# Cross attention, self attention, expert routing, mLSTM, quantised projection with residuals

A Trainium2 kernel in raw Bass, and a series of changes to it. Each change is traced through the code, then its result is given.

The kernel takes 4096 tokens as 32 tiles of 128 rows and gives each engine its own program in one block. `pipeline` calls a list of steps per iteration, each on tile i minus its lag: an unrolled head, a `Fori` loop over pairs, and a tail of `last` iterations that runs only the lagged steps. In attention the vector engine normalises, masks values, subtracts row maxima and adds the result back; Pool computes `rstd` and the block-diagonal `kbd`; the tensor engine does all matrix products and transposes; the scalar engine copies PSUM to SBUF and takes exponentials. Many SBUF buffers have two slots chosen by `par`, while `ps_a` and `ps_v` are single buffers that `project`, `transpose_y` and `out_project` take in turn. Order between engines comes only from semaphore counts, offset per stage by `ATT`, `TB` and `UPD`.

## The inputs

The reference program's inputs, by name, type and shape:

~~~text
x: float32 [64, 64, 128]
ctx_1024: float32 [64, 64, 128]
g_xattn: float32 [2]
g_ffn: float32 [2]
L0_xattn_Wq: float32 [128, 128]
L0_xattn_Wk: float32 [128, 128]
L0_xattn_Wv: float32 [128, 128]
L0_xattn_Wo: float32 [128, 128]
L0_ffn_ln1_w: float32 [2, 128]
L0_ffn_ln1_b: float32 [2, 128]
L0_ffn_ln2_w: float32 [2, 128]
L0_ffn_ln2_b: float32 [2, 128]
L0_ffn_wq: float32 [2, 128, 128]
L0_ffn_wk: float32 [2, 128, 128]
L0_ffn_wv: float32 [2, 128, 128]
L0_ffn_wo: float32 [2, 128, 128]
L0_ffn_bq: float32 [2, 128]
L0_ffn_bk: float32 [2, 128]
L0_ffn_bv: float32 [2, 128]
L0_ffn_bo: float32 [2, 128]
L0_ffn_gate_w: float32 [2, 128, 8]
L0_ffn_gate_b: float32 [2, 8]
L0_ffn_e_w1: float32 [2, 8, 128, 512]
L0_ffn_e_b1: float32 [2, 8, 512]
L0_ffn_e_w2: float32 [2, 8, 512, 128]
L0_ffn_e_b2: float32 [2, 8, 128]
L1_xattn_Wi_w: float32 [8, 384]
L1_xattn_Wi_b: float32 [8]
L1_xattn_Wf_w: float32 [8, 384]
L1_xattn_Wf_b: float32 [8]
L1_xattn_gn_w: float32 [128]
L1_xattn_gn_b: float32 [128]
L1_ffn_weight_int8: int8 [128, 128]
L1_ffn_weight_scale: float32 [128, 1]
L1_ffn_bias: float32 [128]
~~~

## The kernel

This version passes the check below. Parts that the changes do not touch are left out, as marked.

~~~python
from contextlib import ExitStack
import concourse.bass as bass
from concourse import mybir
P = 128
NSEQ, SEQ, D = 64, 64, 128
TOK = NSEQ * SEQ
NT = TOK // P
SPT = P // SEQ
HEADS, HD = 16, 8
MH, MHD = 8, 16
NE, DFF = 8, 512
CH = DFF // P
BLK = 512
NB = TOK // BLK
SUB = BLK // P
LAYERS = 2
EPS = 1e-5
NEG = -1e30
MAGIC = 12582912.0
ROW0_PAIRS = 3.0
F32 = mybir.dt.float32
BF16 = mybir.dt.bfloat16
# ... lines 23 to 25 left out
ALU = mybir.AluOpType
ACT = mybir.ActivationFunctionType
AXX = mybir.AxisListType.X
def seen(eng, sem, value):
    if isinstance(value, int) and value <= 0:
        return
    eng.wait_ge(sem, value)
def capped(value, most):
    return min(value, most) if isinstance(value, int) else value
def arrived(t, par, each):
    return (t - par) * (each // 2) + each
def pipeline(eng, steps, n=NT):
    last = max(lag for lag, _ in steps)
    head = (last + 2) // 2 * 2
    for i in range(head):
        for lag, fn in steps:
            if i - lag >= 0:
                fn(i - lag, (i - lag) % 2)
    with eng.Fori(head // 2, n // 2, 1) as pair:
        i0 = pair * 2
        for u in range(2):
            for lag, fn in steps:
                fn(i0 + (u - lag), (u - lag) % 2)
    for i in range(n, n + last):
        for lag, fn in steps:
            if i - lag < n:
                fn(i - lag, (i - lag) % 2)
def build(nc, A, out):
    with ExitStack() as ctx:
        def sb(name, shape, dt=F32):
            return ctx.enter_context(nc.sbuf_tensor(name, shape, dt))
        def psum(name, cols):
            return ctx.enter_context(nc.psum_tensor(name, [P, cols], F32))
        def sem(name):
            return ctx.enter_context(nc.semaphore(name))
        def tile(buf, t):
            return buf[:, bass.ds(t * P, P)]
# ... lines 63 to 190 left out
        S = {n: sem(n) for n in names.split()}
# ... lines 192 to 195 left out
        ATT = {"x": 0, 0: NT, 1: 2 * NT, "m": 3 * NT}
        TB = {"x": 0, 0: NT, "p0": 2 * NT, 1: 3 * NT, "p1": 4 * NT, "m": 5 * NT}
        UPD = {"x": 0, 0: NT, 1: 2 * NT, "add": 3 * NT, "m": 3 * NT + 1}
# ... lines 199 to 202 left out
        CONSTS = []
        block = ctx.enter_context(nc.Block())
        ROUTE_EXP = 12
        ROUTE_LINKS = (ROUTE_EXP + 5, ROUTE_EXP + 6)
        B2_LINKS = 7 + SUB
        GN_LINKS = 11
        def ROUTE_AT(l, k):
            return sum(ROUTE_LINKS[:l]) + k
        q8ps = ps_x[:, :].bitcast(BF16)[:, 0:P]
        def vec(kind, l):
            c = 2 * kind + l
            return vec_t[:, c:c + 1]
        def b1col(l, e, c):
            k = 14 + (l * NE + e) * CH + c
            return vec_t[:, k:k + 1]
# ... lines 218 to 246 left out
        N_WLOADS = len(small_loads)
        @block.sync
        def _(sp):
            sp.dma_start(x_res[:, :].rearrange("p (t d) -> p t d", d=D), x_v).then_inc(S["x_loaded"], 16)
            for dst, src in small_loads[:N_WLOADS // 2]:
                sp.dma_start(dst, src).then_inc(S["weights_loaded"], 16)
            def ctx_load(base):
                def fn(t, par):
                    if base:
                        seen(sp, S["vb16_ready"], t - 1)
                    else:
                        seen(sp, S["ctx_used"], t - 1)
                    sp.dma_start(ctx_in[:, par, :], ctx_v[bass.ds(t, 1), :, :].rearrange("a p d -> p (a d)")
                                 ).then_inc(ctx_loaded[par], 16)
                    if base:
                        for g in range(2):
                            sp.dma_start(ctx_dup[g * SEQ:(g + 1) * SEQ, par, :, :],
                                         ctxd_v[bass.ds(t, 1), :, :, :].rearrange("a i s d -> i (a s) d")
                                         ).then_inc(dup_loaded[par], 16)
# ... lines 266 to 280 left out
            def store(t, par):
                sp.wait_ge(S["o3_ready"], t + 1)
                sp.dma_start(out_v[bass.ds(t, 1), :, :].rearrange("a p d -> p (a d)"), o3[:, par, :]
                             ).then_inc(out_stored[par], 16)
# ... lines 285 to 288 left out
        def _(pool):
            n = [0]
            def fresh(ins):
                n[0] += 1
                ins.then_inc(S["pool_const"], 1)
                pool.wait_ge(S["pool_const"], n[0])
            def select(ap, pattern, base, mult, cmp=ALU.is_ge, fill=0.0):
                fresh(pool.affine_select(out=ap, in_=ap, compare_op=cmp, fill=fill, base=base,
                                         pattern=pattern, channel_multiplier=mult))
# ... lines 298 to 344 left out
            CONSTS.append(n[0])
            def rstd_step(base):
                def fn(t, par):
                    pool.wait_ge(S["vare_ready"], base + t + 1)
                    pool.tensor_tensor(rstd[:, par:par + 1], vare[:, par:par + 1], mhalf[:, 0:1], ALU.pow
                                       ).then_inc(S["rstd_ready"], 1)
                return fn
            def kbd_step(base):
                def fn(t, par):
                    pool.wait_ge(S["qk_ready"], base + t + 1)
                    seen(pool, S["scores_ready"], base + t - 1)
                    pool.tensor_tensor(kbd[:, par, :, :], kts[:, par:par + 1, :].to_broadcast([P, 8, P]),
                                       kmask[:, :, :], ALU.mult).then_inc(S["kbd_ready"], 1)
                return fn
            def ht_step(base):
                def fn(t, par):
                    pool.wait_ge(S["xts_ready"], TB[base] + t + 1)
                    pool.tensor_copy(tile(h_t, t), xts[:, par, :]).then_inc(S["ht_stored"], 1)
                return fn
            pipeline(pool, [(0, rstd_step(CROSS)), (1, kbd_step(ATT["x"]))])
            pipeline(pool, [(0, rstd_step(NORM0))])
            for l in range(LAYERS):
                pipeline(pool, [(0, rstd_step((SELF0, SELF1)[l])), (1, kbd_step(ATT[l]))])
                if l:
                    pool.wait_ge(S["yexp_ready"], NB * NE)
                pipeline(pool, [(0, rstd_step((PRE0, PRE1)[l])), (1, ht_step(f"p{l}"))])
            def kbd16_step(t, par):
                pool.wait_ge(S["xts_ready"], TB["m"] + t + 1)
                seen(pool, S["scores_ready"], ATT["m"] + t - 1)
                pool.tensor_tensor(kbd[:, par, 0:4, :], cts[:, par:par + 1, :].to_broadcast([P, 4, P]),
                                   kmask4[:, :, :], ALU.mult).then_inc(S["kbd_ready"], 1)
            def vbd16_step(t, par):
                pool.wait_ge(dup_loaded[par], arrived(t, par, 32))
                seen(pool, S["o_ready"], ATT["m"] + t - 1)
                pool.tensor_tensor(vbd16[:, par, :, :, 0:MHD].rearrange("p s h d -> p (s h) d"),
                                   ctx_dup[:, par, :, :].rearrange("p s (h d) -> p (s h) d", d=MHD),
                                   vmask16[:, :, :], ALU.mult).then_inc(S["vb16_ready"], 1)
            def adiag_step(t, par):
                pool.wait_ge(S["avec_ready"], t + 1)
                seen(pool, S["a_ready"], t - 1)
                pool.tensor_tensor(adiag[:, par, :, :], avec[:, par, :].unsqueeze(2).to_broadcast([P, MH, SEQ]),
                                   delta[:, :, :], ALU.mult).then_inc(S["adiag_ready"], 1)
            def grstd_step(t, par):
                pool.wait_ge(S["gve_ready"], t + 1)
                pool.tensor_tensor(grstd[:, par, :], gve[:, par, :], mhalf[:, 0:MH], ALU.pow
                                   ).then_inc(S["grstd_ready"], 1)
            def ybias_step(t, par):
                pool.wait_ge(S["yn_ready"], t + 1)
                seen(pool, S["x_updated"], UPD["m"] + t - 1)
                pool.tensor_tensor(ysq[:, par, :], yn[:, par, :], rowb[:, R_GNB:R_GNB + D], ALU.add
                                   ).then_inc(S["yb_ready"], 1)
            pipeline(pool, [(0, rstd_step(MLSTM)), (2, adiag_step), (1, kbd16_step), (2, vbd16_step),
                            (4, grstd_step), (4, ybias_step)])
            pipeline(pool, [(0, rstd_step(NORM1))])
            def o2_step(t, par):
                pool.wait_ge(S["o1_ready"], t + 1)
                seen(pool, S["o3_ready"], t - 1)
                pool.tensor_tensor(o2[:, par, :], o1[:, par, :], rowb[:, R_B1:R_B1 + D], ALU.add
                                   ).then_inc(S["o2_ready"], 1)
            pipeline(pool, [(0, o2_step)])
        @block.scalar
        def _(act):
            for dst, src in small_loads[N_WLOADS // 2:]:
                act.dma_start(dst, src).then_inc(S["weights_loaded"], 16)
            k = [0]
            def copied(dst, src):
                k[0] += 1
                act.wait_ge(S["setup_t"], k[0])
                nc.scalar.copy(dst, src).then_inc(S["setup_copied"], 1)
            copied(wx[:, :, :].rearrange("p a d -> p (a d)"), ps_s[:, 0:4 * D])
            copied(vec_t[:, :], ps_t[:, 0:78])
# ... lines 416 to 420 left out
            nc.scalar.activation(tg[:, :], rowb[:, R_G:R_G + 4], ACT.Tanh).then_inc(S["setup_copied"], 1)
            def evac_t(base, l, vk, both):
                def fn(t, par):
                    act.wait_ge(S["xt_ready"], TB[base] + t + 1)
                    if base in ("x", 0, 1):
                        seen(act, S["proj_ready"], ATT[base] + t - 1)
                    elif base == "m":
                        seen(act, S["scores_ready"], ATT["m"] + t - 1)
                        seen(act, S["gates_ps"], t - 1)
                        seen(act, S["kbd_ready"], ATT["m"] + t - 1)
                    else:
                        seen(act, S["ht_stored"], int(base[1]) * NT + t - 1)
                        if base == "p0":
                            seen(act, S["logits_ps"], t - 1)
                    if vk is None:
                        i = nc.scalar.copy(xts[:, par, :], ps_x[:, 0:P])
                    else:
                        i = nc.scalar.activation(xts[:, par, :], ps_x[:, 0:P], ACT.Identity,
                                                 bias=vec(vk + 1, l), scale=vec(vk, l))
                    if both:
                        i = nc.scalar.copy(cts[:, par, :], ps_x[:, P:2 * P])
                    i.then_inc(S["xts_ready"], 1)
                return fn
            def evac_qk(base, l):
                def fn(t, par):
                    act.wait_ge(S["proj_ready"], ATT[base] + t + 1)
                    seen(act, S["scores_ready"], ATT[base] + t - 1)
                    seen(act, S["kbd_ready"], ATT[base] + t - 1)
                    if l is None:
                        nc.scalar.copy(qts[:, par, :], ps_a[:, 0:P])
                        i = nc.scalar.copy(kts[:, par, :], ps_a[:, P:2 * P])
                    else:
                        nc.scalar.activation(qts[:, par, :], ps_a[:, 0:P], ACT.Identity, bias=vec(4, l))
                        i = nc.scalar.activation(kts[:, par, :], ps_a[:, P:2 * P], ACT.Identity, bias=vec(5, l))
                    i.then_inc(S["qk_ready"], 1)
                return fn
            def exp_step(base):
                def fn(t, par):
                    act.wait_ge(S["shifted_ready"], ATT[base] + t + 1)
                    seen(act, S["pt_ready"], ATT[base] + t - 1)
                    nc.scalar.activation(probs[:, par, :], shifted[:, par, :], ACT.Exp, scale=HD ** -0.5
                                         ).then_inc(S["probs_ready"], 1)
                return fn
            def evac_pt(base, width):
                def fn(t, par):
                    act.wait_ge(S["pt_ready"], ATT[base] + t + 1)
                    seen(act, S["o_ready"], ATT[base] + t - 1)
                    nc.scalar.copy(probs_t[:, par, 0:width], ps_t[:, 0:width]).then_inc(S["pts_ready"], 1)
                return fn
            def evac_yt(base, l):
                def fn(t, par):
                    act.wait_ge(S["yt_ready"], ATT[base] + t + 1)
                    seen(act, S["outp_ready"], ATT[base] + t - 1)
                    if l is None:
                        i = nc.scalar.copy(yts[:, par, :], ps_a[:, 0:P])
                    else:
                        i = nc.scalar.activation(yts[:, par, :], ps_a[:, 0:P], ACT.Identity, bias=vec(6, l))
                    i.then_inc(S["yts_ready"], 1)
                return fn
            def attention(base, l):
                pipeline(act, [(3, evac_pt(base, 1024)), (1, evac_t(base, l, None if l is None else 0, l is None)),
                               (1, evac_qk(base, l)), (2, exp_step(base)), (3, evac_yt(base, l))])
            def gelu_block(l):
                def fn(b, par):
                    for e in range(NE):
                        for c in range(CH):
                            k = c + 1 + e * CH
                            act.wait_ge(S["hid_ready"], l * NB * NE * CH + b * (NE * CH) + k)
                            if c == 0:
                                seen(act, S["yexp_ready"], l * NB * NE + b * NE + (e - 1))
                            nc.scalar.activation(gel[:, e % 2, c, :], (ps_s, ps_t)[c // 2][:, (c % 2) * BLK:(c % 2 + 1) * BLK],
                                                 ACT.Gelu, bias=b1col(l, e, c)).then_inc(S["gelu_ready"], 1)
                return fn
            attention("x", None)
            for l in range(LAYERS):
                attention(l, l)
                pipeline(act, [(1, evac_t(f"p{l}", l, 2, False))])
                act.wait_ge(S["route_link"], ROUTE_AT(l, ROUTE_EXP))
                nr = (P, NSEQ)[l]
                nt = (NT, 1)[l]
# ... lines 501 to 505 left out
            def gate_exp(t, par):
                act.wait_ge(S["nabs_ready"], t + 1)
                nc.scalar.activation(gexp[:, par, :], gtmp[:, par, :], ACT.Exp).then_inc(S["gexp_ready"], 1)
                act.wait_ge(S["gexp_ready"], t + 1)
                nc.scalar.activation(gln[:, par, :], gexp[:, par, :], ACT.Ln, bias=1.0).then_inc(S["gln_ready"], 1)
            def decay_exp(t, par):
                act.wait_ge(S["shifted_ready"], ATT["m"] + t + 1)
                seen(act, S["ctil_ready"], t - 1)
                nc.scalar.activation(probs[:, par, 0:512], shifted[:, par, 0:512], ACT.Exp).then_inc(S["d_ready"], 1)
                act.wait_ge(S["negmd_ready"], t + 1)
                seen(act, S["yn_ready"], t - 1)
                nc.scalar.activation(emd[:, par, :], negmd[:, par, :], ACT.Exp).then_inc(S["emd_ready"], 1)
            pipeline(act, [(4, evac_pt("m", 512)), (1, evac_t("m", None, None, True)), (2, gate_exp), (3, decay_exp)])
            act.wait_ge(S["amrow_ps"], 1)
            nc.scalar.copy(amrow[:, :], ps_a[0:1, 0:P]).then_inc(S["amrow_done"], 1)
            def evac_q8(t, par):
                act.wait_ge(S["q8t_ps"], t + 1)
                seen(act, S["acc8_ready"], t - 1)
                nc.scalar.copy(q8t[:, par, :], q8ps[:, :]).then_inc(S["q8t_ready"], 1)
            pipeline(act, [(1, evac_q8)])
        @block.tensor
        def _(pe):
            pe.wait_ge(S["pool_const"], CONSTS[0])
            pe.wait_ge(S["weights_loaded"], 16 * N_WLOADS)
            def mm(o, a, b, start=True, stop=True):
                return nc.tensor.matmul(o, a, b, start=start, stop=stop, skip_group_check=True)
            for k in range(4):
                i = nc.tensor.transpose(ps_s[:, k * D:(k + 1) * D], wraw[:, k, :], ident[:, :])
            i.then_inc(S["setup_t"], 1)
            nc.tensor.transpose(ps_t[:, 0:78], vecs[:, :], ident[0:78, 0:78]).then_inc(S["setup_t"], 1)
            for k in range(3):
                i = nc.tensor.transpose(ps_o[:, k * 16:(k + 1) * 16], wg_raw[:, k, :], ident[0:16, 0:16])
            i.then_inc(S["setup_t"], 1)
            mm(ps_a[:, 0:512], ones_row[:, :], rows[:, 0:512]).then_inc(S["setup_t"], 1)
            mm(ps_v[:, 0:12], ones_row[:, :], rows[:, 512:524]).then_inc(S["setup_t"], 1)
            pe.wait_ge(S["dve_setup"], 1)
            nc.tensor.transpose(ps_x[:, 0:P], w8f[:, :], ident[:, :]).then_inc(S["setup_t"], 1)
            pe.wait_ge(S["setup_copied"], 7)
            def ctx_transpose(base, before):
                def fn(t, par):
                    seen(pe, S["xts_ready"], TB[base] + t)
                    pe.wait_ge(ctx_loaded[par], (8 * NT if base == "m" else 0) + arrived(t, par, 16))
                    if not isinstance(t, int):
                        before(t)
                    nc.tensor.transpose(ps_x[:, P:2 * P], ctx_in[:, par, :], ident[:, :]).then_inc(S["ctx_used"], 1)
                return fn
            def transposes(base, nbase):
                def fn(t, par):
                    pe.wait_ge(S["xn_ready"], nbase + t + 1)
                    seen(pe, S["xts_ready"], TB[base] + t)
                    nc.tensor.transpose(ps_x[:, 0:P], xn[:, par, :], ident[:, :]).then_inc(S["xt_ready"], 1)
                return fn
            def project(base, l):
                w = (lambda k: wx[:, k, :]) if l is None else (lambda k: wself[:, l, k, :])
                def fn(t, par):
                    kv = cts if l is None else xts
                    pe.wait_ge(S["xts_ready"], TB[base] + t + 1)
                    seen(pe, S["yts_ready"], ATT[base] + t - 2)
                    seen(pe, S["qk_ready"], ATT[base] + t)
                    mm(ps_a[:, 0:P], w(0), xts[:, par, :])
                    mm(ps_a[:, P:2 * P], w(1), kv[:, par, :])
                    seen(pe, S["x_updated"], UPD[base] + t - 2)
                    seen(pe, S["vbd_ready"], ATT[base] + t)
                    for s in range(SPT):
                        for g in range(2):
                            i = mm(ps_v[g * SEQ:(g + 1) * SEQ, s * D:(s + 1) * D],
                                   kv[:, par, s * SEQ:(s + 1) * SEQ], w(2))
                    i.then_inc(S["proj_ready"], 1)
                return fn
            def scores_need(base, t):
                pe.wait_ge(S["qk_ready"], ATT[base] + t + 1)
                pe.wait_ge(S["kbd_ready"], ATT[base] + t + 1)
                seen(pe, S["shifted_ready"], ATT[base] + t)
            def scores(base, masked):
                def fn(t, par):
                    if masked or isinstance(t, int):
                        scores_need(base, t)
                    if masked:
                        for r in range(2):
                            mm(ps_s3[:, r, :], identb[:, :], causal[:, :, :].rearrange("p a b -> p (a b)"),
                               True, False)
                    for s in range(SPT):
                        for r in range(2):
                            i = mm(ps_s3[s * 64:(s + 1) * 64, r, :],
                                   qts[r * 64:(r + 1) * 64, par, s * SEQ:(s + 1) * SEQ],
                                   kbd[r * 64:(r + 1) * 64, par, :, s * SEQ:(s + 1) * SEQ], not masked, True)
                    i.then_inc(S["scores_ready"], 1)
                return fn
            def transpose_probs(base, n, src):
                def fn(t, par):
                    if base == "m":
                        pe.wait_ge(S["ctil_ready"], t + 1)
                    else:
                        pe.wait_ge(S["probs_ready"], ATT[base] + t + 1)
                    seen(pe, S["pts_ready"], ATT[base] + t)
                    for j in range(n):
                        i = nc.tensor.transpose(ps_t[:, j * P:(j + 1) * P], src[:, par, j * P:(j + 1) * P], ident[:, :])
                    i.then_inc(S["pt_ready"], 1)
                return fn
            def weigh(base, buf, nh, hd):
                def fn(t, par):
                    pe.wait_ge(S["pts_ready"], ATT[base] + t + 1)
                    if base == "m":
                        pe.wait_ge(S["vb16_ready"], t + 1)
                        seen(pe, S["y_ready"], ATT[base] + t)
                    else:
                        pe.wait_ge(S["vbd_ready"], ATT[base] + t + 1)
                        seen(pe, S["y_ready"], ATT[base] + t)
                    o = ps_o[:, 0:SPT * nh * (hd + 1)].rearrange("p (s n) -> p s n", s=SPT)
                    for j in range(nh // 2):
                        a = 2 * j * (hd + 1)
                        i = mm(o[:, :, a:a + 2 * (hd + 1)], probs_t[:, par, j * P:(j + 1) * P],
                               buf[:, par, :, 2 * j:2 * j + 2, :].rearrange("p s h d -> p s (h d)"))
                    i.then_inc(S["o_ready"], 1)
                return fn
            def transpose_y(base):
                def fn(t, par):
                    pe.wait_ge(S["y_ready"], ATT[base] + t + 1)
                    pe.wait_ge(S["qk_ready"], ATT[base] + capped(t + 3, NT))
                    nc.tensor.transpose(ps_a[:, 0:P], y[:, par, :], ident[:, :]).then_inc(S["yt_ready"], 1)
                return fn
            def out_project(base, l):
                def fn(t, par):
                    pe.wait_ge(S["yts_ready"], ATT[base] + t + 1)
                    pe.wait_ge(S["vbd_ready"], ATT[base] + capped(t + 3, NT))
                    if l is None:
                        i = mm(ps_v[:, 0:D], yts[:, par, :], wx[:, 3, :])
                    else:
                        mm(ps_v[:, 0:D], yts[:, par, :], wself[:, l, 3, :], True, False)
                        i = mm(ps_v[:, 0:D], ones_row[:, :], rows[:, R_BO + l * D:R_BO + (l + 1) * D], False, True)
                    i.then_inc(S["outp_ready"], 1)
                return fn
            def attention(base, l, nbase):
                early = [] if l is not None else [(1, ctx_transpose(base, lambda t: scores_need(base, t - 1)))]
                pipeline(pe, early + [(2, scores(base, l is not None)), (1, transposes(base, nbase)),
                              (3, weigh(base, vbd, HEADS, HD)), (1, project(base, l)),
                              (2, transpose_probs(base, HEADS // 2, probs)), (3, transpose_y(base)),
                              (3, out_project(base, l))])
            def logits_step(t, par):
                pe.wait_ge(S["xts_ready"], TB["p0"] + t + 1)
                seen(pe, S["logits_sb"], t)
                mm(ps_a[:, 0:NE], xts[:, par, :], gatew[:, 0, :], True, False)
                mm(ps_a[:, 0:NE], ones_row[:, :], rows[:, R_GB0:R_GB0 + NE], False, True
                   ).then_inc(S["logits_ps"], 1)
            def expert_block(l):
                def hidden(b, e):
                    for c in range(CH):
                        seen(pe, S["gelu_ready"], l * NB * NE * CH + b * (NE * CH) + (e - 1) * CH + c + 1)
                        mm((ps_s, ps_t)[c // 2][:, (c % 2) * BLK:(c % 2 + 1) * BLK], w1[:, e, c * P:(c + 1) * P],
                           h_t[:, bass.ds(b * BLK, BLK)]).then_inc(S["hid_ready"], 1)
                def second(b, e):
                    bank = (ps_o, ps_v)[e % 2]
                    seen(pe, S["acc_ready"], l * NB * NE + b * NE + (e - 1))
                    mm(bank[:, :], ones3[:, :], b2rows[:, e, :, :].rearrange("p s d -> p (s d)"), True, False)
                    for c in range(CH):
                        pe.wait_ge(S["gelu_ready"], l * NB * NE * CH + b * (NE * CH) + e * CH + c + 1)
                        for s in range(SUB):
                            i = mm(bank[:, s * D:(s + 1) * D], gel[:, e % 2, c, s * P:(s + 1) * P],
                                   w2[:, e, c, :], False, c == CH - 1)
                    i.then_inc(S["yexp_ready"], 1)
                def fn(b, par):
                    hidden(b, 0)
                    for e in range(NE):
                        if e + 1 < NE:
                            hidden(b, e + 1)
                        second(b, e)
                return fn
            attention("x", None, CROSS)
            for l in range(LAYERS):
                attention(l, l, (SELF0, SELF1)[l])
# ... lines 676 to 679 left out
                if l == 1:
                    pe.wait_ge(S["hmean_ready"], 1)
                    mm(ps_a[0:NSEQ, 0:NE], hmean[:, :], gatew[:, 1, :]).then_inc(S["seqlog_ready"], 1)
                    pe.wait_ge(S["seq_cw"], 1)
                    mm(ps_a[:, 0:NT * NE], pair_sel[:, :], cwrep[:, :, :].rearrange("q t e -> q (t e)")
# ... lines 685 to 693 left out
            def gates_step(t, par):
                pe.wait_ge(S["xts_ready"], TB["m"] + t + 1)
                seen(pe, S["csum_sb"], t)
                for k, a in enumerate((xts, cts, cts)):
                    mm(ps_a[:, 0:16], a[:, par, :], wg_t[:, k, :], k == 0, False)
                mm(ps_a[:, 0:16], ones_row[:, :], rows[:, R_GI:R_GI + 16], False, True).then_inc(S["gates_ps"], 1)
            def csum_step(t, par):
                pe.wait_ge(S["lsig_ready"], t + 1)
                mm(ps_a[:, 16:24], block_tri[:, :], lsig[:, par, :]).then_inc(S["csum_ps"], 1)
            def decay_step(t, par):
                pe.wait_ge(S["adiag_ready"], t + 1)
                seen(pe, S["shifted_ready"], ATT["m"] + t)
                mm(ps_t[:, 512:1024], identb[:, :], causal[:, :, :].rearrange("p a b -> p (a b)"), True, False)
                mm(ps_t[:, 512:1024], block_ones[:, :], adiag[:, par, :, :].rearrange("p a b -> p (a b)"),
                   False, True).then_inc(S["a_ready"], 1)
            def scores16_need(t):
                pe.wait_ge(S["kbd_ready"], ATT["m"] + t + 1)
                seen(pe, S["ctil_ready"], t)
# ... lines 712 to 726 left out
            pe.wait_ge(S["scale_ready"], 1)
            mm(ps_v[:, 0:1], ones_row[:, :], am1[:, 0:1]).then_inc(S["scale_ps"], 1)
            def q8_transpose(t, par):
                pe.wait_ge(S["q8_ready"], t + 1)
                seen(pe, S["q8t_ready"], t)
                nc.tensor.transpose(q8ps[:, :], q8[:, par, :], identb[:, :]).then_inc(S["q8t_ps"], 1)
            def q8_product(t, par):
                pe.wait_ge(S["q8t_ready"], t + 1)
                seen(pe, S["o1_ready"], t)
                mm(ps_o[:, 0:D], q8t[:, par, :], w8t[:, :]).then_inc(S["acc8_ready"], 1)
            pipeline(pe, [(1, q8_transpose), (2, q8_product)])
        @block.vector
        def _(dve):
            V = nc.vector
            dve.wait_ge(S["weights_loaded"], 16 * N_WLOADS)
            V.tensor_copy(w8f[:, :], w8[:, :].bitcast(I8)).then_inc(S["dve_setup"], 1)
            dve.wait_ge(S["setup_copied"], 7)
            V.tensor_scalar(coef[:, 0:1], tg[:, 0:1], ROW0_PAIRS, None, ALU.mult).then_inc(S["dve_setup"], 1)
            V.tensor_scalar(rowb[:, 0:2 * D], rowb[:, 0:2 * D], tg[:, 1:2], None, ALU.mult).then_inc(S["dve_setup"], 1)
            dve.wait_ge(S["dve_setup"], 3)
            dve.wait_ge(S["x_loaded"], 16)
            dve.wait_ge(S["pool_const"], CONSTS[0])
            V.tensor_scalar(pair_int[:, :], pair_int[:, :], 1, None, ALU.bitwise_and).then_inc(S["dve_setup"], 1)
            dve.wait_ge(S["dve_setup"], 4)
            V.tensor_copy(pair_sel[:, :], pair_int[:, :]).then_inc(S["dve_setup"], 1)
            def sums_step(src):
                def fn(t, par):
                    V.bn_stats(stats[:, par, :], tile(src, t)).then_inc(S["bn_done"], 1)
                return fn
            def stats_step(base):
                def fn(t, par):
                    if isinstance(t, int):
                        dve.wait_ge(S["bn_done"], base + t + 1)
                    V.bn_aggr(mv[:, par, :], stats[:, par, :]).then_inc(S["stats_ready"], 1)
                    dve.wait_ge(S["stats_ready"], base + t + 1)
                    V.tensor_scalar(vare[:, par:par + 1], mv[:, par, 1:2], EPS, None, ALU.add
                                    ).then_inc(S["vare_ready"], 1)
                return fn
            def norm_step(src, base, tb):
                def fn(t, par):
                    dve.wait_ge(S["bn_done"], base + capped(t + 2, NT))
                    dve.wait_ge(S["rstd_ready"], base + t + 1)
                    seen(dve, S["xt_ready"], TB[tb] + t - 1)
                    V.tensor_scalar(xn[:, par, :], tile(src, t), mv[:, par, 0:1], rstd[:, par:par + 1],
                                    ALU.subtract, ALU.mult).then_inc(S["xn_ready"], 1)
                return fn
            def vbd_step(base):
                def fn(t, par):
                    dve.wait_ge(S["proj_ready"], ATT[base] + t + 1)
                    seen(dve, S["o_ready"], ATT[base] + t - 1)
                    V.tensor_tensor(vbd[:, par, :, :, 0:HD].rearrange("p s h d -> p (s h) d"),
                                    ps_v[:, 0:2 * D].rearrange("p (n d) -> p n d", d=HD), vmask[:, :, :],
                                    ALU.mult).then_inc(S["vbd_ready"], 1)
                return fn
            def shift_step(base):
                def fn(t, par):
                    dve.wait_ge(S["scores_ready"], ATT[base] + t + 1)
                    s3 = ps_s[:, :].rearrange("p (h k) -> p h k", k=SEQ)
                    V.tensor_reduce(rowmax[:, par, :], s3, AXX, ALU.max).then_inc(S["max_ready"], 1)
                    dve.wait_ge(S["max_ready"], ATT[base] + t + 1)
                    seen(dve, S["probs_ready"], ATT[base] + t - 1)
                    V.tensor_tensor(shifted[:, par, :].rearrange("p (h k) -> p h k", k=SEQ), s3,
                                    rowmax[:, par, :].unsqueeze(2).to_broadcast([P, HEADS, SEQ]), ALU.subtract
                                    ).then_inc(S["shifted_ready"], 1)
                return fn
            def y_step(base):
                def fn(t, par):
                    dve.wait_ge(S["o_ready"], ATT[base] + t + 1)
                    seen(dve, S["yt_ready"], ATT[base] + t - 1)
                    o = ps_o[:, 0:SPT * HEADS * (HD + 1)].rearrange("p (s h d) -> p s h d", s=SPT, h=HEADS)
                    for s in range(SPT):
                        r = slice(64 * s, 64 * s + 64)
                        i = V.reciprocal(recip[r, par, :].unsqueeze(2), o[r, s, :, HD:HD + 1])
                    i.then_inc(S["recip_ready"], 1)
                    dve.wait_ge(S["recip_ready"], ATT[base] + t + 1)
                    for s in range(SPT):
                        r = slice(64 * s, 64 * s + 64)
                        i = V.tensor_tensor(y[r, par, :].rearrange("p (h d) -> p h d", d=HD), o[r, s, :, 0:HD],
                                            recip[r, par, :].unsqueeze(2).to_broadcast([64, HEADS, HD]), ALU.mult)
                    i.then_inc(S["y_ready"], 1)
                return fn
            def add_step(base, dst, scale):
                def fn(t, par):
                    dve.wait_ge(S["outp_ready"], ATT[base] + t + 1)
                    V.scalar_tensor_tensor(tile(dst, t), ps_v[:, 0:D], scale, tile(dst, t), ALU.mult, ALU.add
                                           ).then_inc(S["x_updated"], 1)
                return fn
            def attention(base, src, nbase, scale):
                pipeline(dve, [(0, sums_step(src)), (1, norm_step(src, nbase, base)), (0, stats_step(nbase)), (2, shift_step(base)),
                               (3, y_step(base)), (1, vbd_step(base)), (3, add_step(base, src, scale))])
            def plain_norm(src, dst, base, upd):
                def fn(t, par):
                    dve.wait_ge(S["bn_done"], base + capped(t + 2, NT))
                    dve.wait_ge(S["rstd_ready"], base + t + 1)
                    V.tensor_scalar(tile(dst, t), tile(src, t), mv[:, par, 0:1], rstd[:, par:par + 1],
                                    ALU.subtract, ALU.mult).then_inc(S["xn_ready"], 1)
                dve.wait_ge(S["x_updated"], upd)
                pipeline(dve, [(0, sums_step(src)), (1, fn), (0, stats_step(base))])
                dve.wait_ge(S["xn_ready"], base + NT)
            def best_two(rows_, n, l):
                k = [ROUTE_AT(l, 0)]
                def link(i):
                    k[0] += 1
                    i.then_inc(S["route_link"], 1)
                    dve.wait_ge(S["route_link"], k[0])
                r = slice(0, rows_)
                lg, c1, c2 = logits[r, 0:n, :], cw[r, 0:n, :], oneh[r, 0:n, :]
                def wide(v):
                    return v[r, 0:n].unsqueeze(2).to_broadcast([rows_, n, NE])
                def first_best(best, hot):
                    link(V.tensor_reduce(best[r, 0:n], lg, AXX, ALU.max))
                    link(V.tensor_tensor(hot, lg, wide(best), ALU.is_equal))
                    link(V.scalar_tensor_tensor(cand[r, 0:n, :], hot, -float(NE), iota8[r, 0:n, :], ALU.mult, ALU.add))
                    link(V.tensor_reduce(first[r, 0:n], cand[r, 0:n, :], AXX, ALU.min))
                    link(V.tensor_tensor(hot, cand[r, 0:n, :], wide(first), ALU.is_equal))
# ... lines 842 to 845 left out
                dve.wait_ge(S["route_exp"], l + 1)
                link(V.tensor_scalar(tw2[r, 0:n], e21[r, 0:n], 1.0, None, ALU.add))
                link(V.reciprocal(tw1[r, 0:n], tw2[r, 0:n]))
                link(V.tensor_tensor(tw2[r, 0:n], e21[r, 0:n], tw1[r, 0:n], ALU.mult))
# ... lines 850 to 857 left out
            def top_step(t, par):
                dve.wait_ge(S["logits_ps"], t + 1)
                V.tensor_copy(logits[:, bass.ds(t, 1), :], ps_a[:, 0:NE].unsqueeze(1)).then_inc(S["logits_sb"], 1)
            def split_b2(l):
                k = [B2_LINKS * l]
                def link(i):
                    k[0] += 1
                    i.then_inc(S["rs_link"], 1)
                    dve.wait_ge(S["rs_link"], k[0])
# ... lines 867 to 878 left out
                def fn(b, par):
                    for e in range(NE):
                        bank = (ps_o, ps_v)[e % 2]
                        dve.wait_ge(S["yexp_ready"], l * NB * NE + b * NE + (e + 1))
                        seen(dve, S["acc_ready"], l * NB * NE + b * NE + e)
                        for s in range(SUB):
                            t = b * SUB + s
                            i = V.scalar_tensor_tensor(tile(inner, t), bank[:, s * D:(s + 1) * D],
                                                       cw[:, bass.ds(t, 1), e], tile(inner, t), ALU.mult, ALU.add)
                        i.then_inc(S["acc_ready"], 1)
# ... lines 889 to 891 left out
            for l in range(LAYERS):
                attention(l, inner, (SELF0, SELF1)[l], 1.0)
                dve.wait_ge(S["x_updated"], UPD[l] + NT)
                nb_ = (PRE0, PRE1)[l]
                steps = [(0, sums_step(inner)), (1, norm_step(inner, nb_, f"p{l}")), (0, stats_step(nb_))]
# ... lines 897 to 925 left out
            V.scalar_tensor_tensor(x_res[:, :], inner[:, :], tg[:, 2:3], x_res[:, :], ALU.mult, ALU.add
                                   ).then_inc(S["x_updated"], 1)
            dve.wait_ge(S["x_updated"], UPD["m"])
            def gates_copy(t, par):
                dve.wait_ge(S["gates_ps"], t + 1)
# ... lines 931 to 935 left out
            def lsig_step(t, par):
                dve.wait_ge(S["gln_ready"], t + 1)
                seen(dve, S["csum_ps"], t - 1)
                V.scalar_tensor_tensor(lsig[:, par, :], gates[:, par, 8:16], 0.0, gln[:, par, :], ALU.min, ALU.subtract
                                       ).then_inc(S["lsig_ready"], 1)
# ... lines 941 to 966 left out
            def h_step(t, par):
                k = [0]
                def link(i):
                    k[0] += 1
                    i.then_inc(S["gn_link"], 1)
                    dve.wait_ge(S["gn_link"], GN_LINKS * t + k[0])
# ... lines 973 to 1003 left out
                dve.wait_ge(S["yb_ready"], t + 1)
                V.tensor_tensor(tile(x_res, t), tile(x_res, t), ysq[:, par, :], ALU.add).then_inc(S["x_updated"], 1)
            pipeline(dve, [(0, sums_step(x_res)), (1, norm_step(x_res, MLSTM, "m")), (0, stats_step(MLSTM)), (3, decay_shift),
                           (2, lsig_step), (3, ctil_step), (2, avec_step), (1, gates_copy), (4, h_step)])
# ... lines 1008 to 1017 left out
            dve.wait_ge(S["scale_ps"], 1)
            V.tensor_copy(xscale[:, 0:1], ps_v[:, 0:1]).then_inc(S["fin_link"], 1)
            dve.wait_ge(S["fin_link"], 4)
            V.reciprocal(xscale[:, 1:2], xscale[:, 0:1]).then_inc(S["fin_link"], 1)
            dve.wait_ge(S["fin_link"], 5)
            def quantise(t, par):
# ... lines 1024 to 1028 left out
                seen(dve, S["q8t_ps"], t - 1)
                V.tensor_scalar(q8[:, par, :], qb[:, par, :], MAGIC, None, ALU.subtract).then_inc(S["q8_ready"], 1)
            def dequantise(t, par):
                dve.wait_ge(S["acc8_ready"], t + 1)
                seen(dve, S["o2_ready"], t - 1)
                V.scalar_tensor_tensor(o1[:, par, :], ps_o[:, 0:D], xscale[:, 0:1], rowb[:, R_WS:R_WS + D], ALU.mult,
                                       ALU.mult).then_inc(S["o1_ready"], 1)
            def finish(t, par):
                dve.wait_ge(S["o2_ready"], t + 1)
                seen(dve, out_stored[par], arrived(t, par, 16) - 16)
                V.scalar_tensor_tensor(o3[:, par, :], o2[:, par, :], tg[:, 3:4], tile(x_res, t), ALU.mult, ALU.add
                                       ).then_inc(S["o3_ready"], 1)
            pipeline(dve, [(0, quantise), (2, dequantise), (3, finish)])
_INS = ['x', 'ctx_1024', 'g_xattn', 'g_ffn', 'L0_xattn_Wq', 'L0_xattn_Wk', 'L0_xattn_Wv', 'L0_xattn_Wo',
# ... lines 1043 to 1047 left out
def kernel(**inputs):
# ... lines 1049 to 1054 left out
    for name in _INS:
# ... lines 1056 to 1059 left out
        args[name] = nc.dram_tensor(f"in_{name}_dram", a.shape, _mybir.dt.from_np(a.dtype), kind="ExternalInput").ap()
    out = nc.dram_tensor("out_0_dram", (NSEQ, SEQ, D), _mybir.dt.float32, kind="ExternalOutput").ap()
# ... lines 1062 to 1065 left out
~~~

## The check

Each version is built for the chip and then run in the instruction-level simulator with its race detector on. The run must end, and the outputs must be finite and agree with the reference within bounds. A version can fail by a data race (a PSUM bank conflict among them), a semaphore race, a deadlock, NaN or inf, wrong values, a read of memory that it has not written, or a refusal by the build. The simulator fills memory that was never written with NaN and refuses most reads of bytes that still belong to an earlier tile.

## Change 1, to the kernel above

~~~diff
--- before.py
+++ after.py
@@ -361,10 +361,10 @@
                     pool.wait_ge(S["xts_ready"], TB[base] + t + 1)
                     pool.tensor_copy(tile(h_t, t), xts[:, par, :]).then_inc(S["ht_stored"], 1)
                 return fn
-            pipeline(pool, [(0, rstd_step(CROSS)), (1, kbd_step(ATT["x"]))])
+            pipeline(pool, [(0, rstd_step(CROSS)), (2, kbd_step(ATT["x"]))])
             pipeline(pool, [(0, rstd_step(NORM0))])
             for l in range(LAYERS):
-                pipeline(pool, [(0, rstd_step((SELF0, SELF1)[l])), (1, kbd_step(ATT[l]))])
+                pipeline(pool, [(0, rstd_step((SELF0, SELF1)[l])), (2, kbd_step(ATT[l]))])
                 if l:
                     pool.wait_ge(S["yexp_ready"], NB * NE)
                 pipeline(pool, [(0, rstd_step((PRE0, PRE1)[l])), (1, ht_step(f"p{l}"))])
@@ -478,8 +478,8 @@
                     i.then_inc(S["yts_ready"], 1)
                 return fn
             def attention(base, l):
-                pipeline(act, [(3, evac_pt(base, 1024)), (1, evac_t(base, l, None if l is None else 0, l is None)),
-                               (1, evac_qk(base, l)), (2, exp_step(base)), (3, evac_yt(base, l))])
+                pipeline(act, [(4, evac_pt(base, 1024)), (2, evac_qk(base, l)), (3, exp_step(base)),
+                               (1, evac_t(base, l, None if l is None else 0, l is None)), (5, evac_yt(base, l))])
             def gelu_block(l):
                 def fn(b, par):
                     for e in range(NE):
@@ -560,11 +560,11 @@
                 def fn(t, par):
                     kv = cts if l is None else xts
                     pe.wait_ge(S["xts_ready"], TB[base] + t + 1)
-                    seen(pe, S["yts_ready"], ATT[base] + t - 2)
+                    seen(pe, S["yts_ready"], ATT[base] + t - 3)
                     seen(pe, S["qk_ready"], ATT[base] + t)
                     mm(ps_a[:, 0:P], w(0), xts[:, par, :])
                     mm(ps_a[:, P:2 * P], w(1), kv[:, par, :])
-                    seen(pe, S["x_updated"], UPD[base] + t - 2)
+                    seen(pe, S["x_updated"], UPD[base] + t - 3)
                     seen(pe, S["vbd_ready"], ATT[base] + t)
                     for s in range(SPT):
                         for g in range(2):
@@ -621,13 +621,13 @@
             def transpose_y(base):
                 def fn(t, par):
                     pe.wait_ge(S["y_ready"], ATT[base] + t + 1)
-                    pe.wait_ge(S["qk_ready"], ATT[base] + capped(t + 3, NT))
+                    pe.wait_ge(S["qk_ready"], ATT[base] + capped(t + 4, NT))
                     nc.tensor.transpose(ps_a[:, 0:P], y[:, par, :], ident[:, :]).then_inc(S["yt_ready"], 1)
                 return fn
             def out_project(base, l):
                 def fn(t, par):
                     pe.wait_ge(S["yts_ready"], ATT[base] + t + 1)
-                    pe.wait_ge(S["vbd_ready"], ATT[base] + capped(t + 3, NT))
+                    pe.wait_ge(S["vbd_ready"], ATT[base] + capped(t + 4, NT))
                     if l is None:
                         i = mm(ps_v[:, 0:D], yts[:, par, :], wx[:, 3, :])
                     else:
@@ -636,11 +636,11 @@
                     i.then_inc(S["outp_ready"], 1)
                 return fn
             def attention(base, l, nbase):
-                early = [] if l is not None else [(1, ctx_transpose(base, lambda t: scores_need(base, t - 1)))]
-                pipeline(pe, early + [(2, scores(base, l is not None)), (1, transposes(base, nbase)),
-                              (3, weigh(base, vbd, HEADS, HD)), (1, project(base, l)),
-                              (2, transpose_probs(base, HEADS // 2, probs)), (3, transpose_y(base)),
-                              (3, out_project(base, l))])
+                early = [] if l is not None else [(1, ctx_transpose(base, lambda t: scores_need(base, t - 2)))]
+                pipeline(pe, early + [(3, scores(base, l is not None)), (4, transpose_probs(base, HEADS // 2, probs)),
+                                      (2, project(base, l)), (1, transposes(base, nbase)),
+                                      (4, weigh(base, vbd, HEADS, HD)), (5, transpose_y(base)),
+                                      (5, out_project(base, l))])
             def logits_step(t, par):
                 pe.wait_ge(S["xts_ready"], TB["p0"] + t + 1)
                 seen(pe, S["logits_sb"], t)
@@ -812,8 +812,8 @@
                                            ).then_inc(S["x_updated"], 1)
                 return fn
             def attention(base, src, nbase, scale):
-                pipeline(dve, [(0, sums_step(src)), (1, norm_step(src, nbase, base)), (0, stats_step(nbase)), (2, shift_step(base)),
-                               (3, y_step(base)), (1, vbd_step(base)), (3, add_step(base, src, scale))])
+                pipeline(dve, [(0, sums_step(src)), (1, norm_step(src, nbase, base)), (0, stats_step(nbase)), (3, shift_step(base)),
+                               (4, y_step(base)), (2, vbd_step(base)), (5, add_step(base, src, scale))])
             def plain_norm(src, dst, base, upd):
                 def fn(t, par):
                     dve.wait_ge(S["bn_done"], base + capped(t + 2, NT))
~~~

Attention steps on the Pool, scalar, tensor and vector engines get longer lags and the scalar and tensor lists are reordered, with the waits in `project`, `transpose_y` and `out_project` renumbered. Two things are to be checked: whether every `out_project` write to `ps_v`, tail iterations included, follows the previous tile's `add_step` read, and whether `transpose_y` writes `ps_a` only after `evac_qk` has read the latest projection.

`out_project` of tile t runs in tensor iteration t + 5 and writes `ps_v[:, 0:D]`, which `add_step` of tile t - 1 reads. While `project` still runs, that iteration holds `project` of tile t + 3, and `seen(pe, S["x_updated"], UPD[base] + t - 3)` there asks for t finished adds. `project` stops after iteration 33.

In iteration 35 `out_project` handles the last tile but one. Its `vbd_ready` target is capped at 32, reached in vector iteration 33, but its predecessor's `add_step` closes vector iteration 34. `probs_ready` leads back to `shift_step` of vector iteration 34 and `y_ready` to `y_step` there; both stand before `add_step`. `evac_yt` itself waits on `yt_ready` and an older `outp_ready`. No wait covers that `add_step` read, so the write to the bank of `ps_v` races it.

`transpose_y` of tile t follows `project` of tile t + 3 in the same iteration, and `capped(t + 4, NT)` waits for `evac_qk` of exactly that tile. `ps_a` is ordered; the tail of `ps_v` is not.

Verdict: it fails with a data race.

Result: the version failed with a data race.

~~~text
PsumBankConflict: PSUM bank conflict (core 0): PE WRITE(ps_v) and the earlier DVE READ(ps_v) both use PSUM bank 7, partitions 0-31, and nothing orders them: the earlier instruction is DVE instruction #383 and engine PE is only synchronized with DVE instructions through #382. Two engines may not access one 2048-byte PSUM bank within the same 32-partition quadrant at the same time, reads included and whether or not their bytes overlap (here partitions 0-127 on DVE and 0-127 on PE): the bank is one single-ported RAM per partition and the hardware does not arbitrate. On trn2 the NEFF runs to completion and NRT reports TRAINIUM_NC_ERROR_TYPE_PSUM_COLLISION (NRT_EXEC_COMPLETED_WITH_ERR, code 1004), a colliding read can return corrupted data and a colliding Activation or DVE write is mostly dropped; measured for every pairing of a PE write, an Activation read or write and a DVE read or write in one block, clean across quadrants and across banks. Order the two with a semaphore wait, or put them on different banks. (neuron-cc's scheduler fences such pairs, in a pass concourse does not run; Tile serializes the accesses to each PSUM bank.)
[cut]
~~~

## Change 2, to the kernel above

~~~diff
--- before.py
+++ after.py
@@ -478,8 +478,8 @@
                     i.then_inc(S["yts_ready"], 1)
                 return fn
             def attention(base, l):
-                pipeline(act, [(3, evac_pt(base, 1024)), (1, evac_t(base, l, None if l is None else 0, l is None)),
-                               (1, evac_qk(base, l)), (2, exp_step(base)), (3, evac_yt(base, l))])
+                pipeline(act, [(4, evac_pt(base, 1024)), (2, evac_qk(base, l)), (3, exp_step(base)),
+                               (1, evac_t(base, l, None if l is None else 0, l is None)), (5, evac_yt(base, l))])
             def gelu_block(l):
                 def fn(b, par):
                     for e in range(NE):
@@ -560,11 +560,11 @@
                 def fn(t, par):
                     kv = cts if l is None else xts
                     pe.wait_ge(S["xts_ready"], TB[base] + t + 1)
-                    seen(pe, S["yts_ready"], ATT[base] + t - 2)
+                    seen(pe, S["yts_ready"], ATT[base] + t - 3)
                     seen(pe, S["qk_ready"], ATT[base] + t)
                     mm(ps_a[:, 0:P], w(0), xts[:, par, :])
                     mm(ps_a[:, P:2 * P], w(1), kv[:, par, :])
-                    seen(pe, S["x_updated"], UPD[base] + t - 2)
+                    seen(pe, S["x_updated"], UPD[base] + t - 3)
                     seen(pe, S["vbd_ready"], ATT[base] + t)
                     for s in range(SPT):
                         for g in range(2):
@@ -621,13 +621,15 @@
             def transpose_y(base):
                 def fn(t, par):
                     pe.wait_ge(S["y_ready"], ATT[base] + t + 1)
-                    pe.wait_ge(S["qk_ready"], ATT[base] + capped(t + 3, NT))
+                    pe.wait_ge(S["qk_ready"], ATT[base] + capped(t + 4, NT))
+                    seen(pe, S["yts_ready"], ATT[base] + t)
                     nc.tensor.transpose(ps_a[:, 0:P], y[:, par, :], ident[:, :]).then_inc(S["yt_ready"], 1)
                 return fn
             def out_project(base, l):
                 def fn(t, par):
                     pe.wait_ge(S["yts_ready"], ATT[base] + t + 1)
-                    pe.wait_ge(S["vbd_ready"], ATT[base] + capped(t + 3, NT))
+                    pe.wait_ge(S["vbd_ready"], ATT[base] + capped(t + 4, NT))
+                    seen(pe, S["x_updated"], UPD[base] + t)
                     if l is None:
                         i = mm(ps_v[:, 0:D], yts[:, par, :], wx[:, 3, :])
                     else:
@@ -636,11 +638,11 @@
                     i.then_inc(S["outp_ready"], 1)
                 return fn
             def attention(base, l, nbase):
-                early = [] if l is not None else [(1, ctx_transpose(base, lambda t: scores_need(base, t - 1)))]
-                pipeline(pe, early + [(2, scores(base, l is not None)), (1, transposes(base, nbase)),
-                              (3, weigh(base, vbd, HEADS, HD)), (1, project(base, l)),
-                              (2, transpose_probs(base, HEADS // 2, probs)), (3, transpose_y(base)),
-                              (3, out_project(base, l))])
+                early = [] if l is not None else [(1, ctx_transpose(base, lambda t: scores_need(base, t - 2)))]
+                pipeline(pe, early + [(3, scores(base, l is not None)), (4, transpose_probs(base, HEADS // 2, probs)),
+                                      (2, project(base, l)), (1, transposes(base, nbase)),
+                                      (4, weigh(base, vbd, HEADS, HD)), (5, transpose_y(base)),
+                                      (5, out_project(base, l))])
             def logits_step(t, par):
                 pe.wait_ge(S["xts_ready"], TB["p0"] + t + 1)
                 seen(pe, S["logits_sb"], t)
@@ -812,8 +814,8 @@
                                            ).then_inc(S["x_updated"], 1)
                 return fn
             def attention(base, src, nbase, scale):
-                pipeline(dve, [(0, sums_step(src)), (1, norm_step(src, nbase, base)), (0, stats_step(nbase)), (2, shift_step(base)),
-                               (3, y_step(base)), (1, vbd_step(base)), (3, add_step(base, src, scale))])
+                pipeline(dve, [(0, sums_step(src)), (1, norm_step(src, nbase, base)), (0, stats_step(nbase)), (3, shift_step(base)),
+                               (4, y_step(base)), (2, vbd_step(base)), (5, add_step(base, src, scale))])
             def plain_norm(src, dst, base, upd):
                 def fn(t, par):
                     dve.wait_ge(S["bn_done"], base + capped(t + 2, NT))
~~~

Attention on the scalar, tensor and vector engines gets longer lags and renumbered waits, `transpose_y` and `out_project` each gain a wait, and Pool's `kbd_step` keeps lag 1. Two things are to be checked: whether no `rstd_step` queued behind `kbd_step` is needed for the `qk_ready` count it awaits, and whether `add_step` reads `ps_v` before the next `out_project` overwrites it.

Pool's list runs `rstd_step` of tile i, then `kbd_step` of tile i - 1, so `kbd_step` of tile t stands behind `rstd_step` of t + 1 and ahead of that of t + 2. Its `qk_ready` count t + 1 comes from `evac_qk` of tile t, which needs `project` of tile t in tensor iteration t + 2, ahead of `transposes` of t + 1. That `project` asks for `xts_ready` t + 1 and `vbd_ready` t; the latter arrives in vector iteration t + 1, after `norm_step` of tile t. The `scores` call before it needs `kbd_step` of t - 1. The newest `rstd` in this chain is tile t's, which Pool has already produced.

`out_project` of tile t waits for `UPD[base] + t`, and `add_step` increments `x_updated` once per tile, so tiles 0 to t - 1 have been read from `ps_v`. The wait does not depend on `project` and holds in tail iterations 34 to 36. That last `add_step` sits in vector iteration t + 4 and, with the steps ahead of it, needs `out_project` of t - 1, `weigh` of t and `project` of t + 2, all in tensor iteration t + 4. No circle closes.

Verdict: it passes the check.

Result: the version passed the check.

## Change 3, on top of change 2

~~~diff
--- before.py
+++ after.py
@@ -361,10 +361,10 @@
                     pool.wait_ge(S["xts_ready"], TB[base] + t + 1)
                     pool.tensor_copy(tile(h_t, t), xts[:, par, :]).then_inc(S["ht_stored"], 1)
                 return fn
-            pipeline(pool, [(0, rstd_step(CROSS)), (1, kbd_step(ATT["x"]))])
+            pipeline(pool, [(0, rstd_step(CROSS)), (2, kbd_step(ATT["x"]))])
             pipeline(pool, [(0, rstd_step(NORM0))])
             for l in range(LAYERS):
-                pipeline(pool, [(0, rstd_step((SELF0, SELF1)[l])), (1, kbd_step(ATT[l]))])
+                pipeline(pool, [(0, rstd_step((SELF0, SELF1)[l])), (2, kbd_step(ATT[l]))])
                 if l:
                     pool.wait_ge(S["yexp_ready"], NB * NE)
                 pipeline(pool, [(0, rstd_step((PRE0, PRE1)[l])), (1, ht_step(f"p{l}"))])
@@ -621,8 +621,7 @@
             def transpose_y(base):
                 def fn(t, par):
                     pe.wait_ge(S["y_ready"], ATT[base] + t + 1)
-                    pe.wait_ge(S["qk_ready"], ATT[base] + capped(t + 4, NT))
-                    seen(pe, S["yts_ready"], ATT[base] + t)
+                    pe.wait_ge(S["qk_ready"], ATT[base] + capped(t + 3, NT))
                     nc.tensor.transpose(ps_a[:, 0:P], y[:, par, :], ident[:, :]).then_inc(S["yt_ready"], 1)
                 return fn
             def out_project(base, l):
~~~

Pool's `kbd_step` moves to lag 2 in attention, and `transpose_y` loses its `yts_ready` wait and lowers its `qk_ready` target by one tile. Two things are to be checked: whether `evac_qk` has read the newest projection in `ps_a` before `transpose_y` overwrites it, and whether `evac_yt` has read the previous transpose there without the removed wait.

In tensor iteration i the list runs `project` of tile i - 2, then `transpose_y` of tile i - 5, and both write `ps_a[:, 0:P]`. The `qk_ready` target of `transpose_y` is now (i - 5) + 3 = i - 2, a count that `evac_qk` of tile i - 3 completes. At i = 10, `project` has written tile 8 while a count of 8 covers tiles 0 to 7 only.

The waits between the two writes do not help. `transposes` asks for `xts_ready` of i - 1, given by `evac_t` in scalar iteration i - 1. `weigh` asks for `pts_ready`, given by `evac_pt`, which the scalar list puts before `evac_qk`. `y_ready` comes from the vector engine's previous iteration. So from the first `transpose_y` call on, it can write `ps_a` before or while `evac_qk` reads the newest projection there: a race on one bank, and the query projection is replaced by a transposed `y`.

For `evac_yt`, `out_project` of tile t - 1 has waited for `yts_ready` t earlier on the same queue, so the previous transpose has been read. The lowered `qk_ready` target alone breaks the order.

Verdict: it fails with a data race.

Result: the version failed with a data race.

~~~text
PsumBankConflict: PSUM bank conflict (core 0): Activation READ(ps_a) and the earlier PE WRITE(ps_a) both use PSUM bank 6, partitions 0-31, and nothing orders them: the earlier instruction is PE instruction #90 and engine Activation is only synchronized with PE instructions through #80. Two engines may not access one 2048-byte PSUM bank within the same 32-partition quadrant at the same time, reads included and whether or not their bytes overlap (here partitions 0-127 on PE and 0-127 on Activation): the bank is one single-ported RAM per partition and the hardware does not arbitrate. On trn2 the NEFF runs to completion and NRT reports TRAINIUM_NC_ERROR_TYPE_PSUM_COLLISION (NRT_EXEC_COMPLETED_WITH_ERR, code 1004), a colliding read can return corrupted data and a colliding Activation or DVE write is mostly dropped; measured for every pairing of a PE write, an Activation read or write and a DVE read or write in one block, clean across quadrants and across banks. Order the two with a semaphore wait, or put them on different banks. (neuron-cc's scheduler fences such pairs, in a pass concourse does not run; Tile serializes the accesses to each PSUM bank.)
[cut]
~~~

## Change 4, on top of change 2

~~~diff
--- before.py
+++ after.py
@@ -361,10 +361,10 @@
                     pool.wait_ge(S["xts_ready"], TB[base] + t + 1)
                     pool.tensor_copy(tile(h_t, t), xts[:, par, :]).then_inc(S["ht_stored"], 1)
                 return fn
-            pipeline(pool, [(0, rstd_step(CROSS)), (1, kbd_step(ATT["x"]))])
+            pipeline(pool, [(0, rstd_step(CROSS)), (2, kbd_step(ATT["x"]))])
             pipeline(pool, [(0, rstd_step(NORM0))])
             for l in range(LAYERS):
-                pipeline(pool, [(0, rstd_step((SELF0, SELF1)[l])), (1, kbd_step(ATT[l]))])
+                pipeline(pool, [(0, rstd_step((SELF0, SELF1)[l])), (2, kbd_step(ATT[l]))])
                 if l:
                     pool.wait_ge(S["yexp_ready"], NB * NE)
                 pipeline(pool, [(0, rstd_step((PRE0, PRE1)[l])), (1, ht_step(f"p{l}"))])
~~~

Pool's `kbd_step` moves from lag 1 to lag 2 in the attention pipelines, behind a later tile's `rstd_step`. Two things are to be checked: whether the waits among `rstd_step`, `kbd_step`, `evac_qk` and `scores` form no cycle, and whether each `kts` and `kbd` slot keeps its tile until `kbd_step` and `scores` respectively have read it.

Pool iteration i now runs `rstd_step` of tile i and then `kbd_step` of tile i - 2, so `kbd_step` of tile t waits behind `rstd_step` of t + 2. That one needs `stats_step` of t + 2, early in vector iteration t + 2, behind `norm_step` of t + 1 and all of vector iteration t + 1. The latter needs `scores` of t - 2, `project` of t - 1, `weigh` of t - 3 and `out_project` of t - 4, all in tensor iteration t + 1, whose newest `kbd` is tile t - 2's, made in Pool iteration t. `evac_qk` of tile t needs `project` of t in tensor iteration t + 2, where `scores` takes `kbd` of t - 1 from Pool iteration t + 1. `scores` of t comes in tensor iteration t + 3. Every wait points to an earlier Pool iteration than the one that holds `kbd_step` of t.

The `kts` slot of tile t is rewritten by `evac_qk` of t + 2, which waits for `kbd_ready` t + 1, the increment of `kbd_step` of t. The `kbd` slot of t is rewritten by `kbd_step` of t + 2, which waits for `scores_ready` t + 1, given when `scores` of t is done.

Verdict: it passes the check.

Result: the version passed the check.

## Change 5, on top of change 4

~~~diff
--- before.py
+++ after.py
@@ -622,7 +622,6 @@
                 def fn(t, par):
                     pe.wait_ge(S["y_ready"], ATT[base] + t + 1)
                     pe.wait_ge(S["qk_ready"], ATT[base] + capped(t + 4, NT))
-                    seen(pe, S["yts_ready"], ATT[base] + t)
                     nc.tensor.transpose(ps_a[:, 0:P], y[:, par, :], ident[:, :]).then_inc(S["yt_ready"], 1)
                 return fn
             def out_project(base, l):
~~~

The explicit `yts_ready` wait is removed from `transpose_y`; its `y_ready` and `qk_ready` waits stay. Two things are to be checked: whether the preceding `out_project` on the tensor engine orders `evac_yt`'s read of `ps_a` before the next `transpose_y` write, and whether that order also holds in the tail, where `project` no longer runs.

`evac_yt` of tile t - 1 reads `ps_a[:, 0:P]` and then increments `yts_ready` to `ATT[base] + t`. `out_project` of tile t - 1 begins with `pe.wait_ge(S["yts_ready"], ATT[base] + t + 1)` for its own tile index, which is that same count t. It is the last step of tensor iteration t + 4, and `transpose_y` of tile t comes in iteration t + 5 on the same queue. The Trainium skill's page "TensorE: Matmul & The Clock Gate" says that matmuls start and complete in program order, and a transpose is a matmul. The write to `ps_a` therefore starts after the read has finished.

`project` runs up to iteration 33, and in iterations 34 to 36 only `transpose_y` writes `ps_a`, for tiles 29 to 31. `out_project` of tiles 28 to 30 still precedes them, with `yts_ready` counts 29 to 31, each equal to the t that is needed. `evac_qk` is covered too: `capped(t + 4, NT)` stays at 32 there, so every projection has been read. Tile 0 has no earlier transpose in its stage, and its `qk_ready` count of 4 covers `project` of tile 3.

Verdict: it passes the check.

Result: the version passed the check.

## Change 6, on top of change 4

~~~diff
--- before.py
+++ after.py
@@ -628,8 +628,7 @@
             def out_project(base, l):
                 def fn(t, par):
                     pe.wait_ge(S["yts_ready"], ATT[base] + t + 1)
-                    pe.wait_ge(S["vbd_ready"], ATT[base] + capped(t + 4, NT))
-                    seen(pe, S["x_updated"], UPD[base] + t)
+                    pe.wait_ge(S["vbd_ready"], ATT[base] + capped(t + 3, NT))
                     if l is None:
                         i = mm(ps_v[:, 0:D], yts[:, par, :], wx[:, 3, :])
                     else:
~~~

In `out_project` the `x_updated` wait is removed and the `vbd_ready` target is lowered by one tile. Two things are to be checked: whether `vbd_step` has read the newest projection in `ps_v` before `out_project` overwrites it, and whether `add_step` has read the previous tile's `ps_v[:, 0:D]` before each `out_project`, tail iterations included.

In tensor iteration i `project` of tile i - 2 writes `ps_v[:, 0:2 * D]`, and `out_project` of tile i - 5 then writes `ps_v[:, 0:D]`. The new target is (i - 5) + 3 = i - 2, which `vbd_step` of tile i - 3 completes. At i = 10 a count of 8 covers tiles 0 to 7, while the values of tile 8 lie in `ps_v`.

`yts_ready` leads back through the scalar queue to `exp_step` of tile i - 3 and so to `shift_step` in vector iteration i, but that list puts `y_step` and then `vbd_step` of tile i - 2 behind it. From the first `out_project` call on, its write and the `vbd_step` read of `ps_v` have no order. They collide on one bank, and half of the value projection can be lost.

For `add_step`, `project` of tile t + 3 waits for t adds before `out_project` of tile t. From iteration 34 on `project` is gone, and in iterations 35 and 36 neither `vbd_ready` 32 nor `y_ready` covers the previous `add_step`. That is a second race, but it lies in the tail, far behind the first.

Verdict: it fails with a data race.

Result: the version failed with a data race.

~~~text
PsumBankConflict: PSUM bank conflict (core 0): DVE READ(ps_v) and the earlier PE WRITE(ps_v) both use PSUM bank 7, partitions 0-31, and nothing orders them: the earlier instruction is PE instruction #91 and engine DVE is only synchronized with PE instructions through #89. Two engines may not access one 2048-byte PSUM bank within the same 32-partition quadrant at the same time, reads included and whether or not their bytes overlap (here partitions 0-127 on PE and 0-127 on DVE): the bank is one single-ported RAM per partition and the hardware does not arbitrate. On trn2 the NEFF runs to completion and NRT reports TRAINIUM_NC_ERROR_TYPE_PSUM_COLLISION (NRT_EXEC_COMPLETED_WITH_ERR, code 1004), a colliding read can return corrupted data and a colliding Activation or DVE write is mostly dropped; measured for every pairing of a PE write, an Activation read or write and a DVE read or write in one block, clean across quadrants and across banks. Order the two with a semaphore wait, or put them on different banks. (neuron-cc's scheduler fences such pairs, in a pass concourse does not run; Tile serializes the accesses to each PSUM bank.)
[cut]
~~~
